# A change to a kernel

A Trainium2 kernel in Tile. Each change is traced through the code before it is run; then its result is given, and at the end why.

## The inputs

From the reference program:

~~~python
kernel_name = 'mk_seq_preln_d1_jaxref_r8_61decb'
_drawn_inputs = setup_inputs
def setup_inputs(seed: int=0):
    np.random.seed(seed)
    _w = jnp.asarray
    def _L0_attn_setup():
        import jax, jax.numpy as jnp
        import numpy as np
        import math
        NH, NKV, D = (32, 8, 128)
        def _alibi_slopes(n):
            cp2 = 2 ** math.floor(math.log2(n))
            base = 2.0 ** (-8.0 / cp2)
            slopes = base ** np.arange(1, cp2 + 1, dtype=np.float32)
            if cp2 != n:
                extra_base = 2.0 ** (-4.0 / cp2)
                extra = extra_base ** np.arange(1, 1 + 2 * (n - cp2), 2, dtype=np.float32)
                slopes = np.concatenate([slopes, extra])
            return slopes.astype(np.float32)
        key = jax.random.key(seed)
        k1, k2, k3 = jax.random.split(key, 3)
        B, S, H = (4, 128, 512)
        qkv_out = NH * D + 2 * NKV * D
        return {'hidden_states': jax.random.normal(k1, (B, S, H), jnp.float32) * 0.02, 'w_qkv': jax.random.normal(k2, (H, qkv_out), jnp.float32) * 0.02, 'w_o': jax.random.normal(k3, (NH * D, H), jnp.float32) * 0.02}
    _L0_attn_in = _L0_attn_setup()
    def _L0_ffn_setup():
        import jax, jax.numpy as jnp
        import numpy as np
        IN_F = 512
        OUT_F = 512
        N_CLUSTERS = 64
        THRESHOLD = 0.01
        TEMPERATURE = 0.1
        BATCH, SEQ = (4, 256)
        key = jax.random.key(seed)
        k1, k2, k3, k4, k5 = jax.random.split(key, 5)
        s = 1.0 / np.sqrt(IN_F)
        return {'input': jax.random.normal(k1, (BATCH, SEQ, IN_F), dtype=jnp.float32), 'weight': jax.random.normal(k2, (OUT_F, IN_F), dtype=jnp.float32) * s, 'bias': jax.random.uniform(k3, (OUT_F,), dtype=jnp.float32, minval=-s, maxval=s), 'centroids': jax.random.normal(k4, (N_CLUSTERS, IN_F), dtype=jnp.float32) * s, 'assignments': jax.random.randint(k5, (OUT_F,), 0, N_CLUSTERS, dtype=jnp.int32)}
    _L0_ffn_in = _L0_ffn_setup()
    _d = {'L0_attn_hidden_states': _L0_attn_in['hidden_states'], 'L0_attn_w_qkv': _L0_attn_in['w_qkv'], 'L0_attn_w_o': _L0_attn_in['w_o'], 'L0_ffn_weight': _L0_ffn_in['weight'], 'L0_ffn_bias': _L0_ffn_in['bias'], 'L0_ffn_centroids': _L0_ffn_in['centroids'], 'L0_ffn_assignments': _L0_ffn_in['assignments']}
    _x0 = _d['L0_attn_hidden_states']
    _d['L0_attn_hidden_states'] = jax.random.normal(jax.random.fold_in(jax.random.key(seed), 1), (8, 256, 512), dtype=_x0.dtype)
    del _x0
    return _d
def setup_inputs(seed=0):
    import zlib
    import numpy as np
    out = dict(_drawn_inputs(seed))
    spreads = {}
    factors = {'L0_ffn_bias': 3.354}
    for name, (base, spread) in spreads.items():
        noise = np.random.default_rng([zlib.crc32(name.encode()), seed]).standard_normal(out[name].shape)
        drawn = base * np.exp(spread * noise) if base else spread * noise
        out[name] = jnp.asarray(drawn.astype(out[name].dtype))
    for name, factor in factors.items():
        out[name] = (out[name] * factor).astype(out[name].dtype)
    return out
~~~

## The kernel

This version passes the check below. Parts that the changes do not touch are left out, as marked.

~~~python
import math
from contextlib import ExitStack
import numpy as np
import concourse.bass as bass
import concourse.bacc as bacc
import concourse.tile as tile
from concourse import mybir
from concourse.bass import ts
from concourse.bass_utils import run_bass_kernel_spmd
from concourse.masks import make_identity
from concourse._compat import with_exitstack
F32 = mybir.dt.float32
# ... lines 13 to 15 left out
AX = mybir.AxisListType
PSUM = bass.MemoryType.PSUM
B, S, H = 8, 256, 512
NH, NKV, D = 32, 8, 128
G = NH // NKV
NCL = 64
P = 128
NC_H = H // P
PT_TOK = 2 * S
NPAIR = B // 2
TPP = PT_TOK // P
NT = B * S // P
EPS = 1e-5
THRESHOLD = 0.01
# ... lines 30 to 35 left out
def sqrt_distances():
    k = np.arange(P)[:, None]
    q = np.arange(S)[None, :]
# ... lines 39 to 41 left out
def block_kernel(
# ... lines 43 to 48 left out
    ffn_bias: bass.AP,
    centroids_t: bass.AP,
# ... lines 51 to 53 left out
):
    nc = tc.nc
    xf = x.flatten_outer_dims()
    of = out.flatten_outer_dims()
    slopes = alibi_slopes(NH)
    ctx.enter_context(tc.manual_schedule())
    const = ctx.enter_context(tc.tile_pool(name="const", bufs=1))
    wpool = ctx.enter_context(tc.tile_pool(name="w", bufs=1))
    work = ctx.enter_context(tc.tile_pool(name="work", bufs=1))
    small = ctx.enter_context(tc.tile_pool(name="small", bufs=4))
    dram = ctx.enter_context(tc.tile_pool(name="dram", bufs=4, space=bass.MemoryType.DRAM))
    p_acc = ctx.enter_context(tc.tile_pool(name="p_acc", bufs=3, space=PSUM))
    p_long = ctx.enter_context(tc.tile_pool(name="p_long", bufs=1, space=PSUM))
    p_sc = ctx.enter_context(tc.tile_pool(name="p_sc", bufs=2, space=PSUM))
    p_tp = ctx.enter_context(tc.tile_pool(name="p_tp", bufs=1, space=PSUM))
    x2_hbm = [dram.tile([PT_TOK, H], F32, tag=f"x2_hbm{p}", name=f"x2_hbm{p}", bufs=1) for p in range(NPAIR - 2)]
    y_hbm = [dram.tile([PT_TOK, H], F32, tag=f"y_hbm{p}", name=f"y_hbm{p}", bufs=1) for p in range(NPAIR - 2)]
    alibi_hbm = [dram.tile([P, G * S], F32, tag=f"al_hbm{kv}", name=f"al_hbm{kv}", bufs=1) for kv in range(NKV)]
    sub = ALU.subtract
    gp, ve = nc.gpsimd.tensor_tensor, nc.vector.tensor_tensor
    def a_side(raw, s1, s2, s4):
        return dict(A11=raw[0], A12=raw[1], A21=raw[2], A22=raw[3], S1=s1, S2=s2, S3=raw[2], S4=s4)
    def b_side(raw, t1, t2, t4):
        return dict(B11=raw[0], B12=raw[1], B21=raw[2], B22=raw[3], T1=t1, T2=t2, T3=raw[1], T4=t4)
    def a_sums(tt, a, which="S1 S2 S3 S4"):
        for s in which.split():
            if callable(a[s]):
                a[s] = a[s]()
            if s == "S1":
                tt(a["S1"], a["A21"], a["A22"], ALU.add)
            elif s == "S2":
                tt(a["S2"], a["S1"], a["A11"], sub)
            elif s == "S3":
                tt(a["S3"], a["A11"], a["A21"], sub)
            else:
                tt(a["S4"], a["A12"], a["S2"], sub)
    def b_sums(tt, b, which="T1 T2 T3 T4"):
        for s in which.split():
# ... lines 92 to 95 left out
            elif s == "T2":
                tt(b["T2"], b["B22"], b["T1"], sub)
            elif s == "T3":
# ... lines 99 to 101 left out
    FACTORS = {1: ("A11", "B11"), 2: ("A12", "B21"), 3: ("S4", "B22"), 4: ("A22", "T4"),
               5: ("S1", "T1"), 6: ("S2", "T2"), 7: ("S3", "T3")}
    def strassen(name, tag, a, b, pairs, c, n):
        ps = {}
        def product(i, bank, first):
            mms = pairs(a[FACTORS[i][0]], b[FACTORS[i][1]])
            for j, (cols, lhsT, rhs) in enumerate(mms):
# ... lines 109 to 112 left out
        def step(i):
            if i in (1, 5):
                pool, t = (p_long, tag) if i == 1 else (p_acc, "acc")
                ps[i] = pool.tile([P, 512], F32, tag=t, name=f"ps_{name}{'ac'[i == 5]}")
            if i in (1, 6, 7, 4):
                product(i, ps[1], i == 1)
                x = c[{1: 0, 6: 1, 7: 3, 4: 2}[i]]
                nc.scalar.copy(x, like(ps[1], x))
            elif i == 2:
                bank = p_acc.tile([P, 512], F32, tag="acc", name=f"ps_{name}b")
                product(2, bank, True)
                nc.vector.tensor_add(c[0], c[0], like(bank, c[0]))
            elif i == 5:
                product(5, ps[5], True)
                nc.vector.tensor_add(c[3], c[3], like(ps[5], c[3]))
            else:
                product(3, ps[5], False)
                nc.vector.tensor_add(c[1], c[1], like(ps[5], c[1]))
        return step
    x2 = {}
    def load_x2(t):
        x2[t] = work.tile([P, H], F32, tag="x2", name=f"x2_{t}", bufs=X2_BUFS)
        nc.sync.dma_start(x2[t], xf[ts(t, P), :])
    xn_sb = {}
    wv, wk, wq, wo = {}, {}, {}, {}
    HH = H // 2
    def load_wv(p, half, behind=None):
        w = wpool.tile([P, NC_H, 512], F32, tag="wv", name="wv")
        if behind is not None:
            nc.gpsimd.tensor_copy(w[:, 0, :1], behind[:, 0, :1])
        nc.sync.dma_start(
            w, w_qkv[:, (NH + NKV) * D + half * 512 : (NH + NKV) * D + (half + 1) * 512]
            .rearrange("(c p) n -> p c n", p=P))
        wv[p, half] = [w[:, 2 * k : 2 * k + 2, ts(m, HH)] for m in range(2) for k in range(2)]
    def load_w_ffn():
        w = wpool.tile([P, NC_H, H], F32, tag="wv", name="w_ffn")
        nc.sync.dma_start(w, w_ffn_t.rearrange("(c p) n -> p c n", p=P))
        return w
    def load_wk(p, j):
        w = wpool.tile([P, NC_H, 2 * D], F32, tag="wk", name="wk")
        nc.sync.dma_start(
            w, w_qkv[:, (NH + 2 * j) * D : (NH + 2 * j + 2) * D].rearrange("(c p) n -> p c n", p=P))
        wk[p, j] = [w[:, 2 * k : 2 * k + 2, ts(m, D)] for m in range(2) for k in range(2)]
    def sum_weights(tt, blocks, at, n, which="S1 S2 S3 S4"):
        s = wpool.tile([P, 3, 2, n], F32, tag="e_t", name="e_t")
        blocks[at] = a_side(blocks[at], *(s[:, j] for j in range(3)))
        a_sums(tt, blocks[at], which)
    def load_wq(g):
        kv = g % NKV
        w = wpool.tile([P, NC_H, G * D], F32, tag="wq", name="wq", bufs=2)
        nc.sync.dma_start(
            w, w_qkv[:, kv * G * D : (kv + 1) * G * D].rearrange("(c p) n -> p c n", p=P))
        v = w.rearrange("p (k c) (e m d) -> p k c e m d", k=2, e=2, m=2)
        s = [lambda n=n, b=b: wpool.tile([P, 2, 2, D], F32, tag=f"wq_{n}", name=f"wq_{n}", bufs=b)
             for n, b in (("s1", 2), ("s2", 1), ("s4", 1))]
        wq[g] = a_side([v[:, k, :, :, m, :] for m in range(2) for k in range(2)], *s)
    def load_wo(g):
        kv = g % NKV
        w = wpool.tile([P, 2, 2, 2, HH], F32, tag="wo", name="wo", bufs=2)
        nc.sync.dma_start(
            w.rearrange("p e k n c -> p (e k) (n c)"),
            w_o[kv * G * D : (kv + 1) * G * D, :].rearrange("(h p) n -> p h n", p=P))
        t = [lambda n=n, b=b: wpool.tile([P, 2, HH], F32, tag=f"wo_{n}", name=f"wo_{n}", bufs=b)
             for n, b in (("t1", 2), ("t2", 1), ("t4", 1))]
        wo[g] = b_side([w[:, :, k, n, :] for k in range(2) for n in range(2)], *t)
    for i in range(TPP):
        load_x2(i)
    load_wk(0, 0)
    load_wq(0)
    eps = const.tile([P, 1], F32, name="eps")
    nc.gpsimd.memset(eps, EPS)
    ones = const.tile([P, P], F32, name="ones")
    nc.gpsimd.memset(ones, 1.0)
    ident = const.tile([P, P], F32, name="ident")
    make_identity(nc, ident)
    dist_sb = const.tile([P, S], F32, name="dist_sb")
    nc.gpsimd.dma_start(dist_sb, dist)
    hits_any = const.tile([P, NCL], F32, name="hits_any")
    nc.vector.memset(hits_any, 0.0)
    cent = const.tile([P, NC_H, NCL], F32, name="cent")
    bias_bc = const.tile([P, H], F32, name="bias_bc")
    def norm_stats(*tiles):
        n = len(tiles)
        mv = small.tile([P, 2, 2], F32, tag="mv", name="mv", bufs=2)[:, :n]
        for j, t in enumerate(tiles):
            stats = small.tile([P, 6], F32, tag="stats", name=f"stats_{t}")
# ... lines 199 to 215 stand in the diff
        for c in range(NC_H):
            nc.tensor.transpose(tp[:, ts(c, P)], xn[:, ts(c, P)], ident)
        copy(dst, tp.rearrange("p (c q) -> p c q", c=NC_H))
    xT = {}
    xB = {}
    def norm_tile(p, i, **kw):
        if i == 0:
            xT[p] = work.tile([P, NC_H, PT_TOK], F32, tag="xT", name="xT", bufs=2)
        t = p * TPP + i
        transpose_into(xT[p][:, :, ts(i, P)], xn_sb[t], t, **kw)
    def sum_x(p, which):
        if p in xB:
            b_sums(ve, xB[p], which)
            return
        s = work.tile([P, 3, 2, S], F32, tag="xT_t", name="xT_t")
        xB[p] = b_side([xT[p][:, 2 * k : 2 * k + 2, ts(n, S)] for k in range(2) for n in range(2)],
                       *(s[:, j] for j in range(3)))
        b_sums(ve, xB[p], which)
    kT_sb, qT_sb, v_sb = {}, {}, {}
    def project_v(p, half, i):
        if i == 0:
            v_sb[p, half] = work.tile([P, TPP, 512], F32, tag="v", name="v", bufs=2)
        v = v_sb[p, half]
        return strassen("v", "aw", wv[p, half], xB[p],
                        lambda w, x: [(slice(0, HH), x[:, c, ts(i, P)], w[:, c, :]) for c in range(2)],
                        [v[:, n * 2 + i, ts(m, HH)] for m in range(2) for n in range(2)], HH)
    def project_k(p, j):
        kT = kT_sb[p, j] = work.tile([P, 2, PT_TOK], F32, tag="kT", name="kT", bufs=2)
        return strassen("k", "aw", wk[p, j], xB[p],
                        lambda w, x: [(slice(0, S), w[:, c, :], x[:, c, :]) for c in range(2)],
                        [kT[:, m, ts(n, S)] for m in range(2) for n in range(2)], S)
    def project_q(g):
        qT = qT_sb[g] = work.tile([P, G, PT_TOK], F32, tag="qT", name="qT", bufs=2)
        v = qT.rearrange("p (e m) t -> p e m t", m=2)
        return strassen("q", "aq", wq[g], xB[g // NKV],
                        lambda w, x: [(ts(e, S), w[:, c, e, :], x[:, c, :]) for e in range(2) for c in range(2)],
                        [v[:, :, m, ts(n, S)] for m in range(2) for n in range(2)], 512)
    bias_sb = {}
    def alibi_bias(g):
        p, kv = divmod(g, NKV)
        t = bias_sb[g] = work.tile([P, G, S], F32, tag="alibi", name="alibi", bufs=2)
        if p == 0:
            for h in range(G):
                nc.gpsimd.tensor_scalar(t[:, h, :], dist_sb, -slopes[kv * G + h], None, ALU.mult)
            nc.sync.dma_start(alibi_hbm[kv], t.rearrange("p h q -> p (h q)"))
        else:
# ... lines 262 to 268 stand in the diff
        t0 = bb * S
        bias = bias_sb[g]
        if i == 0:
            s_sb[u] = work.tile([P, K0 + K1], F32, tag="s", name="s", bufs=3)
        s = s_sb[u]
        sc = p_sc.tile([P, 512], F32, tag="sc", name="sc")
        if i < 2:
            hh = 2 * i
            nc.tensor.matmul(sc, lhsT=kT[:, t0 : t0 + P], rhs=qT[:, hh : hh + 2, t0 : t0 + S],
                             start=True, stop=True)
            nc.vector.scalar_tensor_tensor(
                s[:, hh * S : (hh + 2) * S], sc, D ** -0.5,
                bias[:, hh : hh + 2, :].rearrange("p h q -> p (h q)"), ALU.mult, ALU.add)
        else:
            nc.tensor.matmul(sc, lhsT=kT[:, t0 + P : t0 + S], rhs=qT[:, :, t0 + P : t0 + S],
                             start=True, stop=True)
            nc.vector.scalar_tensor_tensor(
                s[:, K0:].rearrange("p (h q) -> p h q", h=G), sc.rearrange("p (h q) -> p h q", h=G),
                D ** -0.5, bias[:, :, :P], ALU.mult, ALU.add)
    def over_keys(s, r, which, op):
        a, b = which * J0, 2 * J0 + which * J1
        first, second = r[:, a : a + J0], r[:, b : b + J1]
        nc.vector.tensor_reduce(first, s[:, :K0].rearrange("p (j q) -> p j q", q=32), AX.X, op, apply_transpose=True)
        nc.vector.tensor_reduce(second, s[:, K0:].rearrange("p (j q) -> p j q", q=32), AX.X, op, apply_transpose=True)
        late = first.rearrange("p (h i) -> p h i", h=G)[:, :, 4:8]
# ... lines 294 to 301 stand in the diff
        for on, a, op in ((has_max, 0, ALU.max), (has_sum, J0, ALU.add)):
            if on:
                nc.vector.tensor_reduce(row[a : a + J0], tp[a : a + J0, :P].rearrange("j (c q) -> j q c", q=32),
                                        AX.X, op)
        if has_sum:
# ... lines 307 to 318 stand in the diff
        if i == 0:
            k0 = s[:, :K0].rearrange("p (h q) -> p h q", h=G)
            gp(k0, k0, mx, sub)
        else:
            k1 = s[:, K0:].rearrange("p (h q) -> p h q", h=G)
            ve(k1, k1, mx[:, :, P:], sub)
    o_sb = {}
    def attend(u, e):
        g, bb = divmod(u, 2)
        p, kv = divmod(g, NKV)
# ... lines 329 to 335 stand in the diff
            o_sb[u] = oT, a_side([oT[:, :, k, m, :] for m in range(2) for k in range(2)],
                                 *(o_s[:, j] for j in range(3)))
        oT = o_sb[u][0]
        hh = 2 * e
        av = p_acc.tile([P, 512], F32, tag="acc", name="av")
        av3 = av.rearrange("p (h q) -> p h q", h=2)
        nc.tensor.matmul(av, lhsT=v[:, i0, vc], rhs=pT[:, hh * S : (hh + 2) * S], start=True, stop=False)
        nc.tensor.matmul(av3[:, :, P:S], lhsT=v[:, i0 + 1, vc],
                         rhs=pT[:, K0 + hh * P : K0 + (hh + 2) * P].rearrange("p (h q) -> p h q", h=2),
                         start=False, stop=True)
# ... lines 346 to 352 stand in the diff
        c11, c12, c21, c22 = (x2[t + m][:, ts(n, HH)] for m in range(2) for n in range(2))
        snap = None if direct else work.tile([P, 3, HH], F32, tag="snap", name="snap")
        ps = {}
        def product(i, bank, first):
            x, y = a[FACTORS[i][0]], b[FACTORS[i][1]]
            for e in range(2):
                nc.tensor.matmul(bank[:, :HH], lhsT=x[:, e, :], rhs=y[:, e, :], start=first and e == 0,
                                 stop=e == 1, skip_group_check=True)
        def step(i):
            if i in (1, 6, 7, 4):
                if i == 1:
                    ps[1] = p_long.tile([P, 512], F32, tag="aw", name="ps_oa")
                product(i, ps[1], i == 1)
                if i == 4:
                    nc.vector.tensor_add(c21, c21, ps[1][:, :HH])
                else:
                    j, c = {1: (0, c11), 6: (1, c12), 7: (2, c22)}[i]
                    if direct:
                        nc.vector.tensor_add(c, c, ps[1][:, :HH])
                        return
                    nc.scalar.copy(snap[:, j], ps[1][:, :HH])
                    late_adds.append((c, snap[:, j]))
            elif i == 2:
                bank = p_acc.tile([P, 512], F32, tag="acc", name="ps_ob")
                product(2, bank, True)
                nc.vector.tensor_add(c11, c11, bank[:, :HH])
            else:
                if i == 5:
                    ps[5] = p_acc.tile([P, 512], F32, tag="acc", name="ps_oc")
                product(i, ps[5], i == 5)
                c = c22 if i == 5 else c12
                nc.vector.tensor_add(c, c, ps[5][:, :HH])
        return step
    def flush_adds():
        for c, s in late_adds:
# ... lines 388 to 399 stand in the diff
            nc.tensor.matmul(lg[:, :NCL], lhsT=xnT[:, c, :], rhs=cent[:, c, :],
                             start=c == 0, stop=c == NC_H - 1)
# ... lines 402 to 408 stand in the diff
    def ffn_dense(t, w_ffn):
        xnT = xnT_sb[t]
        ps = p_acc.tile([P, 512], F32, tag="acc", name="ps_f")
        for c in range(NC_H):
            nc.tensor.matmul(ps, lhsT=xnT[:, c, :], rhs=w_ffn[:, c, :],
                             start=c == 0, stop=c == NC_H - 1)
        y_sb[t] = ps
    def ffn_bias_add(t, y=None):
        if y is None:
            y = work.tile([P, H], F32, tag="y", name="y", bufs=2)
        nc.vector.tensor_add(y, y_sb[t], bias_bc)
        y_sb[t] = y
# ... lines 421 to 431 stand in the diff
        y, qsel = y_sb[t], ffn_sb[t]
        if t in SPLIT:
            nc.vector.tensor_scalar(y, y, qsel, None, ALU.mult)
        else:
            nc.vector.scalar_tensor_tensor(y, y, qsel, x2[t], ALU.mult, ALU.add)
        if p < NPAIR - 2:
            stores.append((y_hbm[p][ts(i, P), :], y))
            stores.append((x2_hbm[p][ts(i, P), :], x2[t]))
    NG = NPAIR * NKV
    NU = 2 * NG
    SPP = 2 * NKV
    onehot = const.tile([NCL, H], F32, name="onehot")
    def load_assignments():
        asg = work.tile([NCL, H], I32, tag="y", name="asg", bufs=2)
        nc.sync.dma_start(asg, assignments.partition_broadcast(NCL))
        return asg
    def onehot_of_columns(asg):
        wrap = work.tile([NCL, H], F32, tag="y", name="wrap", bufs=2)
        nc.vector.tensor_copy(onehot, asg)
        nc.vector.tensor_scalar(wrap, onehot, 0.0, float(NCL), ALU.is_lt, ALU.mult)
        nc.vector.tensor_add(onehot, onehot, wrap)
        nc.vector.tensor_scalar(onehot, onehot, 0.0, float(NCL - 1), ALU.max, ALU.min)
        cid_i = const.tile([NCL, 1], I32, name="cid_i")
        nc.gpsimd.iota(cid_i, pattern=[[0, 1]], base=0, channel_multiplier=1)
# ... lines 456 to 462 stand in the diff
    for i in range(14):
        nc.tensor.matmul(tp1[:, :P], lhsT=ones, rhs=ones, start=True, stop=True)
    found01 = norm_stats(0, 1)
    normalise(found01)
    found23 = norm_stats(2, 3)
    norm_tile(0, 0)
    sum_x(0, "")
# ... lines 470 to 490 stand in the diff
    w_ffn = None
# ... lines 492 to 497 stand in the diff
        p, kv = divmod(g, NKV)
        slot = u % SPP
        own, old, out_ = u < NU, 0 < u <= NU, u >= 2
        more_q, more_p = own and g + 1 < NG, own and p + 1 < NPAIR
        r = small.tile([P, 2 * (J0 + J1)], F32, tag="r", name="r", bufs=2) if own or old else None
        nothing = lambda i: None
        if own:
            scores(u, 0)
            scores(u, 1)
# ... lines 507 to 513 stand in the diff
            e = project_v(p, slot // 8, bb)
        elif own and slot in (3, 7, 11):
            e = project_k(p, (slot + 1) // 4)
        elif more_p and slot == 15:
            e = project_k(p + 1, 0)
        if more_q:
            if bb == 0:
                q = project_q(g + 1)
            qq = q
        ww = {}
        def w(*steps):
            for i in steps:
                if out_:
                    if i == 1:
                        ww[0] = project_out(u - 2)
                    ww[0](i)
        t_ffn = None
# ... lines 531 to 548 stand in the diff
            t_norm = (p + 1) * TPP + 2 * (slot - 10)
        elif own and p > 0 and slot in (2, 4) and p < NPAIR - 1:
# ... lines 551 to 568 stand in the diff
            if old:
                nc.scalar.activation(s_sb[u - 1], s_sb[u - 1], AF.Exp)
        def sum_old():
            if old:
                over_keys(s_sb[u - 1], r, 1, ALU.add)
        alone = NU - 2 <= u < NU
        def rows_max():
            if alone:
                over_quadrants(u, r, True, False)
        def rows():
# ... lines 579 to 586 stand in the diff
                sum_x(p + 1, "T1 T2")
        def av(i):
            if out_:
                attend(u - 2, i)
                if i == 1:
                    a_sums(gp, o_sb[u - 2][1])
        def x(i):
            if more_p and slot in (11, 12):
                norm_tile(p + 1, 2 * (slot - 11) + i)
# ... lines 596 to 618 stand in the diff
        if bb == 0:
            if own and g + 2 < NG:
                load_wq(g + 2)
            if more_q:
                alibi_bias(g + 1)
                a_sums(gp, wq[g + 1], "S4")
            if slot in (2, 6, 10) and own or more_p and slot == 14:
                sum_weights(gp, wk, (p + (slot == 14), (slot + 2) // 4 % 4), D)
        else:
            if own and g + 2 < NG:
                a_sums(gp, wq[g + 2], "S1 S2 S3")
            if own:
                b_sums(gp, wo[g], "T1 T3")
            if more_q:
                load_wo(g + 1)
        if own and slot in (0, 4, 8):
            load_wk(p, slot // 4 + 1)
        if more_p and slot == 12:
            load_wk(p + 1, 0)
        if own and slot == 1 and 0 < p < NPAIR - 1 or u == NU - 6:
            w_ffn = load_w_ffn()
        if own and slot == (6 if 0 < p < NPAIR - 1 else 4):
            load_wv(p, 1)
        if more_p and slot == 10:
            load_wv(p + 1, 0)
        if more_p and slot == 8:
            for i in range(TPP):
                load_x2((p + 1) * TPP + i)
        if u == 2:
            asg = load_assignments()
        if u == NU - 3:
            y_late = work.tile([P, TPP, H], F32, tag="v", name="y_late", bufs=2)
        if u == NU - 1:
            for i, (tag, pool) in enumerate((("xT", work), ("wq", wpool))):
                both = []
                for hbm in (x2_hbm[i], y_hbm[i]):
                    t = pool.tile([P, TPP, H], F32, tag=tag, name=f"back_{tag}", bufs=2)
                    nc.sync.dma_start(t, hbm.rearrange("(i p) h -> p i h", p=P))
                    both.append(t)
# ... lines 658 to 702 stand in the diff
        "w_qkv": np.ascontiguousarray(inputs["L0_attn_w_qkv"]),
        "w_o": np.ascontiguousarray(inputs["L0_attn_w_o"]),
        "w_ffn_t": np.ascontiguousarray(np.asarray(inputs["L0_ffn_weight"]).T),
        "ffn_bias": np.ascontiguousarray(inputs["L0_ffn_bias"]),
        "centroids_t": np.ascontiguousarray(np.asarray(inputs["L0_ffn_centroids"]).T),
        "assignments": np.ascontiguousarray(inputs["L0_ffn_assignments"]),
        "dist": sqrt_distances(),
    }
    nc = bacc.Bacc("TRN2", target_bir_lowering=False, num_devices=1)
    args = [
        nc.dram_tensor(f"in_{name}", a.shape, mybir.dt.from_np(a.dtype), kind="ExternalInput").ap()
        for name, a in arrays.items()
    ]
    args.append(nc.dram_tensor("out_0", (B, S, H), F32, kind="ExternalOutput").ap())
    with tile.TileContext(nc) as tc:
        block_kernel(tc, *args)
    r = run_bass_kernel_spmd(nc, [{f"in_{name}": a for name, a in arrays.items()}], core_ids=[0])
    return r.results[0]["out_0"]
~~~

## The check

Each version is built for the chip and then run in the instruction-level simulator with its race detector on. The run must end, and the outputs must be finite and agree with the reference within bounds. A version can fail by a data race, a semaphore race, a deadlock, NaN or inf, wrong values, a read of memory that it has not written, or a refusal by the build. The simulator fills memory that was never written with NaN and refuses most reads of bytes that still belong to an earlier tile. Tile gives a tile its slot at its first write; tiles of one tag take their slots in the order in which the code first writes them, while other ready work may be reordered; a deadlock over slots is found when the kernel is built.

## Change 1, to the kernel above

~~~diff
--- before.py
+++ after.py
@@ -199,17 +199,24 @@
             nc.vector.bn_stats(stats, x2[t])
             nc.vector.bn_aggr(mv[:, j], stats)
         return mv, tiles
-    def normalise(found, tags=("xn", "xn")):
+    def norm_root(found):
         mv, tiles = found
-        n = len(tiles)
-        rstd = small.tile([P, 2], F32, tag="rstd", name="rstd", bufs=2)[:, :n]
+        rstd = small.tile([P, 2], F32, tag="rstd", name="rstd", bufs=2)[:, : len(tiles)]
         nc.scalar.activation(rstd, mv[:, :, 1], AF.Sqrt, bias=eps)
+        return mv, tiles, rstd
+    def norm_scale(found):
+        mv, tiles, rstd = found
         nc.vector.reciprocal(rstd, rstd)
-        shift = small.tile([P, 2], F32, tag="shift", name="shift", bufs=2)[:, :n]
+        shift = small.tile([P, 2], F32, tag="shift", name="shift", bufs=2)[:, : len(tiles)]
         nc.vector.scalar_tensor_tensor(shift, mv[:, :, 0], -1.0, rstd, ALU.mult, ALU.mult)
+        return tiles, rstd, shift
+    def norm_write(found, tags=("xn", "xn")):
+        tiles, rstd, shift = found
         for j, t in enumerate(tiles):
             xn = xn_sb[t] = work.tile([P, H], F32, tag=tags[j], name=f"xn_{t}", bufs=2)
             nc.scalar.activation(xn, x2[t], AF.Identity, bias=shift[:, j : j + 1], scale=rstd[:, j : j + 1])
+    def normalise(found, tags=("xn", "xn")):
+        norm_write(norm_scale(norm_root(found)), tags)
     def transpose_into(dst, xn, t, tp=None, copy=nc.scalar.copy):
         if tp is None:
             tp = p_tp.tile([P, 512], F32, tag="tp", name=f"tpx_{t}")
@@ -262,7 +269,7 @@
             nc.sync.dma_start(t.rearrange("p h q -> p (h q)"), alibi_hbm[kv])
     K0, K1 = G * S, G * P
     J0, J1 = K0 // 32, K1 // 32
-    s_sb, r_sb, bc_sb = {}, {}, {}
+    s_sb, inv_sb, bc_sb = {}, {}, {}
     def scores(u, i):
         g, bb = divmod(u, 2)
         qT, kT = qT_sb[g], kT_sb[g // NKV, g % NKV // 2][:, g % 2, :]
@@ -294,8 +301,6 @@
         nc.vector.tensor_tensor(late, late, second.rearrange("p (h i) -> p h i", h=G), op)
     def over_quadrants(u, r, has_max, has_sum):
         lo, hi = (0 if has_max else J0), (2 * J0 if has_sum else J0)
-        if not has_max and u >= NU:
-            nc.vector.memset(r[:, :J0], 0.0)
         tp = p_tp.tile([P, 512], F32, tag="tp", name="tp_r")
         nc.tensor.transpose(tp[:hi, :P], r[:, :hi], ident)
         row = small.tile([2 * J0, 32], F32, tag="row", name="row", bufs=2)
@@ -307,12 +312,14 @@
             nc.vector.reciprocal(row[J0:], row[J0:])
         hbm = dram.tile([2 * J0, 32], F32, tag="row_hbm", name="row_hbm")
         nc.sync.dma_start(hbm[lo:hi], row[lo:hi])
-        if u not in bc_sb:
-            bc_sb[u] = work.tile([P, 2, G, S], F32, tag="bc", name="bc")
-        bc = bc_sb[u]
         for on, i in ((has_max, 0), (has_sum, 1)):
             if on:
-                nc.sync.dma_start(bc[:, i].rearrange("p h q -> p (h q)"),
+                if i == 0 or u == 0:
+                    bc_sb[u] = work.tile([P, 2, G, S], F32, tag="bc", name="bc")
+                to = bc_sb[min(u, NU - 1)][:, i if u < NU else 0]
+                if i == 1:
+                    inv_sb[u - 1] = to
+                nc.sync.dma_start(to.rearrange("p h q -> p (h q)"),
                                   hbm[ts(i, J0)].rearrange("j q -> (j q)").partition_broadcast(P))
     def subtract_max(u, i):
         s, mx = s_sb[u], bc_sb[u][:, 0]
@@ -329,7 +336,7 @@
         v = v_sb[p, kv // 4]
         vc = ts(kv % 4, D)
         i0 = bb * 2
-        pT, inv = s_sb[u], bc_sb[u + 1][:, 1]
+        pT, inv = s_sb[u], inv_sb[u]
         if e == 0:
             oT = work.tile([P, 2, 2, 2, P], F32, tag="oT", name="oT")
             o_s = work.tile([P, 3, 2, P], F32, tag="o_s", name="o_s")
@@ -346,7 +353,7 @@
         ve(oT[:, e].rearrange("p k m q -> p k (m q)"), av3, inv[:, hh : hh + 2, :], ALU.mult)
     late_adds = []
     def project_out(u):
-        direct = u >= NU - 2
+        direct = u == NU - 1
         g, bb = divmod(u, 2)
         a, b = o_sb[u][1], wo[g]
         t = g // NKV * TPP + bb * 2
@@ -388,12 +395,12 @@
             gp(c, c, s, ALU.add)
         late_adds.clear()
     y_sb, xnT_sb, stores = {}, {}, []
-    def ffn_transpose(t, tag="xnT", tp=None):
+    def ffn_transpose(t, tag="xnT", **kw):
         xnT_sb[t] = work.tile([P, NC_H, P], F32, tag=tag, name=f"xnT_{tag}")
-        transpose_into(xnT_sb[t], xn_sb[t], t, tp)
+        transpose_into(xnT_sb[t], xn_sb[t], t, **kw)
     ffn_sb = {}
     SPLIT = (1, 2, 3)
-    def ffn_clusters(t):
+    def ffn_logits(t):
         xnT = xnT_sb[t]
         lg = p_sc.tile([P, 512], F32, tag="sc", name="lg")
         for c in range(NC_H):
@@ -402,7 +409,10 @@
         nmax = small.tile([P, 1], F32, tag="cmax", name="cmax")
         nc.vector.tensor_reduce(nmax, lg[:, :NCL], AX.X, ALU.max, negate=True)
         nc.vector.tensor_scalar(nmax, nmax, 1.0 / TEMPERATURE, None, ALU.mult)
-        e = small.tile([P, NCL], F32, tag="e", name="e", bufs=2)
+        ffn_sb[t] = lg, nmax
+    def ffn_exp(t):
+        lg, nmax = ffn_sb[t]
+        e = small.tile([P, NCL], F32, tag="e", name="e", bufs=3)
         esum = small.tile([P, 1], F32, tag="esum", name="esum")
         nc.scalar.activation(e, lg[:, :NCL], AF.Exp, bias=nmax, scale=1.0 / TEMPERATURE, accum_out=esum)
         ffn_sb[t] = e, esum
@@ -421,11 +431,11 @@
     def ffn_hits(t):
         e, esum = ffn_sb[t]
         nc.vector.reciprocal(esum, esum)
-        hits = small.tile([P, NCL], F32, tag="hits", name="hits", bufs=1)
-        nc.vector.tensor_scalar(hits, e, esum, THRESHOLD, ALU.mult, ALU.is_gt)
+        nc.vector.tensor_scalar(e, e, esum, THRESHOLD, ALU.mult, ALU.is_gt)
+        nc.vector.tensor_tensor(hits_any, hits_any, e, ALU.max)
+    def ffn_qsel(t):
         qsel = small.tile([P, 1], F32, tag="qsel", name="qsel")
-        nc.vector.tensor_reduce(qsel, hits, AX.X, ALU.max)
-        nc.vector.tensor_tensor(hits_any, hits_any, hits, ALU.max)
+        nc.vector.tensor_reduce(qsel, ffn_sb[t][0], AX.X, ALU.max)
         ffn_sb[t] = qsel
     def ffn_end(t):
         p, i = divmod(t, TPP)
@@ -456,7 +466,7 @@
         cid = const.tile([NCL, 1], F32, name="cid")
         nc.vector.tensor_copy(cid, cid_i)
         nc.vector.tensor_scalar(onehot, onehot, cid, None, ALU.is_equal)
-    warm = small.tile([P, 1], F32, tag="esum", name="warm")
+    warm = small.tile([P, 1], F32, tag="qsel", name="warm")
     nc.scalar.activation(warm, eps, AF.Sqrt)
     tp1 = p_sc.tile([P, 512], F32, tag="sc", name="tpx_1")
     tp2 = p_sc.tile([P, 512], F32, tag="sc", name="tpx_2")
@@ -470,21 +480,22 @@
     normalise(found23, tags=("y", "y"))
     norm_tile(0, 1, tp=tp1, copy=nc.vector.tensor_copy)
     alibi_bias(0)
-    sum_weights(gp, wk, (0, 0), D)
+    sum_weights(gp, wk, (0, 0), D, "S1")
+    load_wv(0, 0, wk[0, 0]["S1"])
+    a_sums(gp, wk[0, 0], "S2 S3 S4")
     a_sums(gp, wq[0], "S1 S2")
+    load_wq(1)
+    load_wo(0)
+    nc.sync.dma_start(cent, centroids_t.rearrange("(c p) n -> p c n", p=P))
+    nc.sync.dma_start(bias_bc, ffn_bias.partition_broadcast(P))
     k, q = project_k(0, 0), project_q(0)
     k(1)
     norm_tile(0, 2, tp=tp2, copy=nc.vector.tensor_copy)
     k(2)
     norm_tile(0, 3)
-    load_wv(0, 0, wk[0, 0]["S1"])
-    load_wq(1)
-    load_wo(0)
-    nc.sync.dma_start(cent, centroids_t.rearrange("(c p) n -> p c n", p=P))
-    nc.sync.dma_start(bias_bc, ffn_bias.partition_broadcast(P))
     sum_x(0, "T1 T2 T3 T4")
     a_sums(gp, wq[0], "S3 S4")
-    q(1), k(6), q(2), k(7), k(5), k(4), k(3), q(6), q(7), q(5)
+    q(1), q(2), k(6), k(7), k(5), k(4), k(3), q(6), q(7), q(5)
     sum_weights(ve, wv, (0, 0), HH, "S1 S2")
     q(4), q(3)
     a_sums(gp, wq[1], "S1 S2 S3")
@@ -492,6 +503,7 @@
     y_late = None
     back = []
     last = NT - TPP
+    first_late = last - TPP
     found = None
     for u in range(NU + 2):
         g, bb = divmod(u, 2)
@@ -507,7 +519,7 @@
         flush_adds()
         if bb == 0 and g >= 1:
             b_sums(gp, wo[g - 1], "T2 T4")
-        if old:
+        if 0 < u < NU:
             subtract_max(u - 1, 0)
         e, qq = nothing, nothing
         if own and slot in (0, 1, 8, 9):
@@ -531,18 +543,20 @@
         if own and 3 <= slot < 7 and 0 < p < NPAIR - 1:
             t_ffn = (p - 1) * TPP + slot - 3
         if u >= NU - 2:
-            t_ffn = (NPAIR - 2) * TPP + u - (NU - 2)
+            t_ffn = first_late + u - (NU - 2)
         def f(part):
             if t_ffn is not None:
                 if part == 0:
                     ffn_transpose(t_ffn)
                 elif part == 1:
-                    ffn_clusters(t_ffn)
+                    ffn_logits(t_ffn)
+                    ffn_exp(t_ffn)
                     ffn_dense(t_ffn, w_ffn)
                 elif part == 2:
-                    ffn_bias_add(t_ffn, y_late[:, t_ffn % TPP, :] if t_ffn // TPP == NPAIR - 2 else None)
+                    ffn_bias_add(t_ffn, y_late[:, t_ffn % TPP, :] if t_ffn >= first_late else None)
                 else:
                     ffn_hits(t_ffn)
+                    ffn_qsel(t_ffn)
                     ffn_end(t_ffn)
         t_norm = None
         if more_p and slot in (10, 11):
@@ -551,18 +565,18 @@
             t_norm = (p - 1) * TPP + slot - 2
         elif u in (NU - 3, NU - 1):
             t_norm = (NPAIR - 2) * TPP + u - (NU - 3)
-        def stats():
+        def norm(part):
             nonlocal found
             if t_norm is not None:
-                found = norm_stats(t_norm, t_norm + 1)
+                found = (lambda _: norm_root(norm_stats(t_norm, t_norm + 1)), norm_scale, norm_write)[part](found)
         def max_and_old():
-            if own:
-                scores(u, 2)
-                over_keys(s_sb[u], r, 0, ALU.max)
+            scores(u, 2)
+            over_keys(s_sb[u], r, 0, ALU.max)
             if old:
                 subtract_max(u - 1, 1)
             if own and slot in (0, 8):
                 a_sums(ve, wv[p, slot // 8], "S3 S4")
+        def more_sums():
             if more_p and slot == 14:
                 sum_x(p + 1, "T3 T4")
         def exp_old():
@@ -579,8 +593,7 @@
             over_quadrants(u, r, own and not alone, old)
         def behind_rows():
             f(3)
-            if t_norm is not None:
-                normalise(found)
+            norm(1)
             if own and (slot == 7 or slot == 15 and more_p):
                 sum_weights(ve, wv, (p, 1) if slot == 7 else (p + 1, 0), HH, "S1 S2")
             if more_p and slot == 13:
@@ -596,23 +609,34 @@
         if u == 4:
             onehot_of_columns(asg)
         if bb == 0 and own:
-            qq(1), e(1), max_and_old(), e(2), f(0), av(0), e(6), exp_old(), av(1), rows_max(), f(1), e(7), qq(2)
-            f(2), stats(), e(5), e(4), qq(6), e(3), x(0), w(1), x(1), sum_old(), w(5, 6), qq(7), w(2)
+            qq(1), e(1), max_and_old(), e(2), f(0), av(0), e(6), exp_old(), av(1), more_sums(), rows_max(), f(1), e(7), qq(2)
+            f(2), norm(0), e(5), e(4), qq(6), e(3), x(0), w(1), x(1), sum_old(), w(5, 6), qq(7), w(2)
             rows() if old else over_quadrants(u, r, True, False)
-            behind_rows(), w(7, 3, 4)
+            behind_rows(), w(7, 3), norm(2), w(4)
+        elif u < NU - 1:
+            e(1), qq(4), e(2), max_and_old(), f(0), e(6), av(0), exp_old(), e(7), av(1), f(1), e(5), qq(5)
+            f(2), norm(0), e(4), e(3), x(0), w(1), x(1), sum_old(), w(5, 6), qq(3), w(2)
+            rows(), behind_rows(), w(7, 3), norm(2), w(4)
         elif own:
-            e(1), qq(4), e(2), max_and_old(), f(0), e(6), av(0), exp_old(), e(7), av(1), rows_max(), f(1), e(5), qq(5)
-            f(2), stats(), e(4), e(3), x(0), w(1), x(1), sum_old(), w(5, 6), qq(3), w(2)
-            rows(), behind_rows(), w(7, 3, 4)
+            max_and_old(), f(0), av(0), exp_old(), av(1), rows_max(), f(1)
+            f(2), norm(0), w(1), sum_old(), w(5, 6, 2)
+            rows(), subtract_max(u, 0), subtract_max(u, 1)
+            f(3), norm(1), w(7)
+            nc.scalar.activation(s_sb[u], s_sb[u], AF.Exp)
+            w(3), norm(2), w(4)
         elif bb == 0:
-            max_and_old(), exp_old(), f(0), av(0), av(1), w(1, 2), sum_old(), f(1), rows(), f(2), f(3), w(6, 5, 3, 7, 4)
+            sum_old(), f(0), av(0), av(1), rows(), f(1), w(1, 5), f(2), w(6, 2, 7, 3, 4), f(3)
+        else:
+            av(0), f(0), av(1), f(1)
             normalise(norm_stats(last, last + 1), tags=("y", "y"))
-        else:
-            f(0), f(1), av(0), av(1), f(2), f(3)
+            w(1), f(2), w(2, 5, 6)
             ffn_transpose(last)
-            w(1, 2, 6, 5, 3)
-            found = norm_stats(last + 2)
-            w(7, 4)
+            w(3)
+            found = norm_root(norm_stats(last + 2))
+            w(7)
+            ffn_logits(last)
+            w(4)
+            f(3)
         for dst, src in stores:
             nc.sync.dma_start(dst, src)
         stores.clear()
@@ -658,45 +682,61 @@
                 back.append(both)
             y_last = [work.tile([P, 2, H], F32, tag=tag, name=f"y_{tag}", bufs=2) for tag in ("kT", "alibi")]
     y_of = lambda i: y_last[i // 2][:, i % 2, :]
-    ffn_clusters(last), ffn_dense(last, w_ffn)
-    normalise(found)
+    norm_write(norm_scale(found))
+    ffn_dense(last, w_ffn)
     ffn_transpose(last + 1, "snap")
     normalise(norm_stats(last + 3))
-    ffn_bias_add(last, y_of(0)), ffn_hits(last)
-    ffn_clusters(last + 1), ffn_dense(last + 1, w_ffn)
-    ffn_transpose(last + 2)
-    ffn_end(last)
-    tp = p_acc.tile([P, 512], F32, tag="acc", name="tpx_late")
-    ffn_transpose(last + 3, "o_s", tp)
-    ffn_clusters(last + 2)
-    ffn_bias_add(last + 1, y_of(1)), ffn_hits(last + 1)
-    ffn_clusters(last + 3)
+    ffn_exp(last)
+    ffn_logits(last + 1)
+    ffn_exp(last + 1)
+    ffn_transpose(last + 2, copy=nc.vector.tensor_copy)
+    ffn_dense(last + 1, w_ffn)
+    ffn_transpose(last + 3, "o_s", tp=p_acc.tile([P, 512], F32, tag="acc", name="tpx_late"), copy=nc.vector.tensor_copy)
+    ffn_hits(last), ffn_qsel(last), ffn_bias_add(last, y_of(0))
+    ffn_logits(last + 2)
+    ffn_exp(last + 2)
+    ffn_logits(last + 3)
+    ffn_hits(last + 1)
+    ffn_exp(last + 3)
     ffn_hits(last + 2), ffn_hits(last + 3)
     ffn_dense(last + 2, w_ffn)
     cnt = p_tp.tile([P, 512], F32, tag="tp", name="cnt")
     nc.tensor.matmul(cnt[:NCL, :P], lhsT=hits_any, rhs=ones, start=True, stop=True)
     csel = work.tile([NCL, P], F32, tag="oT", name="csel")
     nc.vector.tensor_scalar(csel, cnt[:NCL, :P], 0.0, None, ALU.is_gt)
-    rsel = p_acc.tile([P, 512], F32, tag="acc", name="rsel")
+    rsel = p_tp.tile([P, 512], F32, tag="tp", name="rsel")
     nc.tensor.matmul(rsel, lhsT=csel, rhs=onehot, start=True, stop=True)
     ffn_dense(last + 3, w_ffn)
+    for i in (2, 3, 1):
+        ffn_qsel(last + i)
+    ffn_bias_add(last + 1, y_of(1))
     rsel_sb = work.tile([P, H], F32, tag="s", name="rsel_sb", bufs=3)
     nc.scalar.copy(rsel_sb, rsel)
+    for i in (2, 3):
+        gp_y = y_of(i)
+        nc.gpsimd.tensor_scalar(gp_y, bias_bc, ffn_sb[last + i], None, ALU.mult)
+        gp(gp_y, gp_y, x2[last + i], ALU.add)
     for t in SPLIT:
         xt, yt = back[0][0][:, t, :], back[0][1][:, t, :]
         gp(yt, yt, rsel_sb, ALU.mult)
         gp(xt, xt, yt, ALU.add)
-        nc.sync.dma_start(of[ts(t, P), :], xt)
-    ffn_end(last + 1)
-    for n, t in enumerate(t for t in range(NT) if t not in SPLIT):
+        nc.gpsimd.dma_start(of[ts(t, P), :], xt)
+    n = 0
+    for t in range(NT):
+        if t in SPLIT:
+            continue
         p, i = divmod(t, TPP)
-        xt, yt = (back[p][0][:, i, :], back[p][1][:, i, :]) if p < NPAIR - 2 else (x2[t], y_sb[t])
-        if t == last:
-            ffn_bias_add(last + 3, y_of(3)), ffn_end(last + 3)
-        if n == 2:
-            ffn_bias_add(last + 2, y_of(2)), ffn_end(last + 2)
+        if t >= last + 2:
+            nc.vector.scalar_tensor_tensor(y_of(i), y_sb[t], ffn_sb[t], y_of(i), ALU.mult, ALU.add)
+        elif t >= last:
+            ffn_end(t)
+        if p < NPAIR - 2:
+            xt, yt = back[p][0][:, i, :], back[p][1][:, i, :]
+        else:
+            xt, yt = x2[t], y_of(i) if t >= last else y_sb[t]
         nc.vector.copy_predicated(xt, rsel.bitcast(I32), yt)
-        (nc.sync if t % 2 == 0 else nc.scalar).dma_start(of[ts(t, P), :], xt)
+        (nc.sync if n % 2 == 0 else nc.scalar).dma_start(of[ts(t, P), :], xt)
+        n += 1
 def kernel(**inputs):
     arrays = {
         "x": np.ascontiguousarray(inputs["L0_attn_hidden_states"]),
~~~

### Trace

1. Hunks, in the diff's order.
 - `normalise` is split into `norm_root`, `norm_scale`, `norm_write` (tags rstd, shift, xn).
 - `r_sb` becomes `inv_sb`.
 - `over_quadrants` loses its `memset(r[:, :J0], 0.0)`. The `bc` tile (bufs=1) is now allocated per max pass, and the sums of u=NU go to `bc_sb[NU-1][:, 0]`.
 - `attend` reads `inv_sb[u]`.
 - `direct` becomes `u == NU - 1`.
 - `ffn_clusters` is split into logits and exp (lg in p_sc, `e` bufs=3). `ffn_hits` works in place and `ffn_qsel` is separate.
 - `warm` moves to tag qsel.
 - In the prologue, `load_wv`, `load_wq(1)`, `load_wo(0)` and q(2) come earlier.
 - The loop schedules are rewritten: u=NU-1 gets its own branch, and u=NU drops `max_and_old` and `exp_old`.
 - In the tail, rsel moves to p_tp, the final adds are reordered, and gpsimd `tensor_scalar` and DMAs are added.

2. Constants: NG = 4·8 = 32, NU = 64, K0 = 1024, K1 = 512, J0 = 32, J1 = 16. `r` is [P, 96], tag "r", bufs=2. NT = 16, last = 12, first_late = 8.

3. Norm split. `norm(0)`, `norm(1)`, `norm(2)` are called in that order in every branch where `t_norm` is set. `norm(1)` is inside `behind_rows` for u < 63 and explicit at u=63. At u=63, t_norm = 10, and all three parts appear. At u=65, `found = norm_root(norm_stats(last + 2))` comes after w(1), w(2, 5, 6), w(3). Those complete c11 and c12 of x2[14]; w(7) and w(4) touch only x2[15]. This closes.

4. `bc` slots: can the single buffer deadlock?
 - u=0 allocates bc_sb[0] and fills half 0. u=1 allocates bc_sb[1], fills both halves, and sets inv_sb[0].
 - u=62: `rows_max()` allocates bc_sb[62] after `subtract_max(61, 0)`, `subtract_max(61, 1)` and av(0), av(1) of unit 60, which are the last readers of bc_sb[61]. `rows()` then writes half 1 and sets inv_sb[61].
 - u=63: the allocation of bc_sb[63] follows the readers of bc_sb[62]: `subtract_max(62, ·)` and attend(61).
 - u=64: `to = bc_sb[63][:, 0]` overwrites the max half after `subtract_max(63, 0)` and `(63, 1)`, which were issued at u=63. attend(62) reads half 1 and attend(63) reads half 0. The tracked dependencies order these.
 No cycle is found.

5. The removed memset: which calls have `has_max` False and `has_sum` True?
 - There `lo` = 32 and `hi` = 2·J0 = 64, and `nc.tensor.transpose(tp[:hi, :P], r[:, :hi], ident)` reads columns 0..63 of `r`. The line is unchanged, so it also reads columns 0..31, which the call does not need.
 - u=62 and u=63: `rows()` passes `own and not alone` = False. Earlier in the same trip `max_and_old()` ran `over_keys(s_sb[u], r, 0, ALU.max)`. With a = 0 and b = 64 it writes columns 0..31 and 64..79, so columns 0..31 hold this tile's data. These trips close.

6. u=64: `own` is False and `old` is True, since 0 < 64 <= 64, so a fresh `r` is created.
 - The branch is `sum_old(), f(0), av(0), av(1), rows(), ...`. `sum_old` calls `over_keys(s_sb[63], r, 1, ALU.add)` with a = 32 and b = 80, which writes columns 32..63 and 80..95. `late` is a slice of `first`, hence also inside 32..63.
 - `rows()` is only `over_quadrants(u, r, own and not alone, old)`, so (64, r, False, True). The transpose reads r[:, 0:64].
 - Who writes r[:, 0:32] of this tile? `max_and_old` is not called at u=64, and `rows_max` does nothing because `alone` is False. The deleted line was the only writer: its condition `not has_max and u >= NU` names exactly this trip.
 - The slot: "r" has two buffers and every trip from 0 to 64 makes one tile, so this tile follows one from an earlier trip. Columns 0..31 still hold that tile's maxima, and the new tile never claimed them by a write.
 - The transpose therefore reads 32 columns × 4 bytes = 128 bytes per partition that still belong to an earlier tile. The simulator refuses most such reads.

7. Would the values have mattered? In `in.T @ identity`, column i of `r` reaches only row i of tp. Rows 0..31 are not used, because the reduce runs only with `a = J0`, and `hbm[lo:hi]` starts at 32. The arithmetic would have come out right, so the fault lies in the read itself. It is on every schedule, since no instruction writes those bytes for this tile.

8. Prologue. `load_wv(0, 0, wk[0, 0]["S1"])` needs S1, and `sum_weights(gp, wk, (0, 0), D, "S1")` precedes it. S2, S3, S4 follow on gpsimd before k(6), k(7), k(4) use them. `e_t` (one buffer) is taken again by `sum_weights(ve, wv, ...)` after k(3), the last k step. q(2) uses raw A12 and B21, and c[0] was copied by q(1). This closes.

9. `direct` for unit 62: the snaps are appended at u=64 and `flush_adds()` runs at the start of u=65, before `normalise(norm_stats(last, last + 1), ...)` reads x2[12] and x2[13]. `snap` is reused by `ffn_transpose(last + 1, "snap")` only later. This closes.

10. Tail buffers.
 - lg has two banks: logits(14) follows exp(12), and logits(15) follows exp(13).
 - `e` has three: exp(15) follows qsel(12), which frees one. esum has four buffers for four tiles.
 - acc has three: dense(12), dense(13), tpx_late. dense(14) follows `ffn_bias_add(last, ...)`, and dense(15) can take tpx_late's slot, freed by its vector copy.
 - rsel in the one p_tp bank follows cnt, whose only reader is csel.
 No deadlock shows.

11. Tail operands. The gpsimd `tensor_scalar` reads bias_bc and a [P, 1] qsel and writes y_last, all SBUF; the Trainium skill's PSUM page bars GpSimd from PSUM, and nothing here is there. `scalar_tensor_tensor(y_of(i), y_sb[t], ...)` has one PSUM input, y_sb[t], within VectorE's limit of one. It gives q·ps + (q·bias + x2), the intended sum. `ffn_qsel` runs for 13, 14, 15 before use. This closes.

12. Weighing. No build refusal or slot cycle appeared in the printed lines, and the other reorderings close. The one fault is in step 6: at u=64 the transpose reads `r[:, :32]`, which only the deleted memset wrote, in a slot an earlier `r` tile used. It is met whatever the timing, before any output is stored. The forecast is a refused read of another tile's bytes.

Verdict before the run: it reads memory that it has not written, or goes out of bounds (chance of passing: 6 in 100).

### Result

The version passed the check. It also gave the right result on a Trainium2 chip.

## Why change 1 passed

A near version deadlocked:

~~~text
DeadlockException: Deadlock detected!
Tile e_8600 (needed by I-8602, InstActivation from kernel.py::417) is waiting for a slot of tag 'e' (without tag= or offset=, a tile's tag is its name) of pool 'small' (bufs=3); all of that tag's slots are held by e_8548, e_8559, e_8589.
If the tiles on a line above must be live at the same time, raise bufs= for their tag or give some of them another tag.
  line 757, in kernel: with tile.TileContext(nc) as tc:
~~~

From that version to this one:

~~~diff
--- before.py
+++ after.py
@@ -693,11 +693,11 @@
     ffn_dense(last + 1, w_ffn)
     ffn_transpose(last + 3, "o_s", tp=p_acc.tile([P, 512], F32, tag="acc", name="tpx_late"), copy=nc.vector.tensor_copy)
+    ffn_hits(last), ffn_qsel(last), ffn_bias_add(last, y_of(0))
     ffn_logits(last + 2)
     ffn_exp(last + 2)
     ffn_logits(last + 3)
+    ffn_hits(last + 1)
     ffn_exp(last + 3)
-    ffn_bias_add(last, y_of(0))
-    for i in range(4):
-        ffn_hits(last + i)
+    ffn_hits(last + 2), ffn_hits(last + 3)
     ffn_dense(last + 2, w_ffn)
     cnt = p_tp.tile([P, 512], F32, tag="tp", name="cnt")
@@ -708,5 +708,5 @@
     nc.tensor.matmul(rsel, lhsT=csel, rhs=onehot, start=True, stop=True)
     ffn_dense(last + 3, w_ffn)
-    for i in range(4):
+    for i in (2, 3, 1):
         ffn_qsel(last + i)
     ffn_bias_add(last + 1, y_of(1))
~~~

The tightest place in the tail is tag `e`: `bufs=3`, while the four late tiles each write one in `ffn_exp`. Since `ffn_hits` now works in place, an `e` lives until `ffn_qsel` reads it. The passing code writes `ffn_hits(last), ffn_qsel(last), ffn_bias_add(last, y_of(0))` before `ffn_exp(last + 3)`, so the first slot is free when the fourth `e` needs it.

The near version wrote all four `ffn_hits` after `ffn_exp(last + 3)` and all four `ffn_qsel` later still. Its message says `e_8600`, needed by an `InstActivation`, waits while `e_8548`, `e_8559` and `e_8589` hold all three slots. Likely these are the late exps: the fourth waits for `ffn_qsel(last)`, which stands on VectorE behind `ffn_hits(last + 3)`, which needs the fourth exp. The rule, three slots against four live tiles, comes from the code and the message.

The dropped memset is harmless to the values: at u=64 columns 0 to 31 of `r` reach only rows 0 to 31 of `tp`, while the reduce starts at `J0` and `hbm[lo:hi]` at 32. The Trainium skill gives the transpose as `in.T @ identity`.

The trace in hindsight. Step 6 went wrong. It found rightly that at u=64 nothing writes `r[:, :J0]` ("the new tile never claimed them by a write"), then assumed that the simulator refuses the transpose's read of them, though the check refuses most such reads, not all. The run refused nothing.

Likely this read, the data operand of a TensorE transpose, is not among the "most reads of bytes that still belong to an earlier tile" that the simulator refuses; no run isolates this. With two slots the u=64 tile takes one that an earlier tile used, and every trip from 1 to 63 writes all 96 columns with maxima and sums, so no NaN fill was there either.

Step 7 had already shown that the contents cannot reach an output; step 12 should have weighed that the simulator refuses most such reads, not all, and asked whether the transpose's read is one of them. Step 10 stated the deciding order, "exp(15) follows qsel(12), which frees one", correctly. The close of step 7, that the fault lies in the read itself on every schedule, falls with step 6, and so does the forecast of step 12. Step 8 misnames one reader: by `FACTORS`, S4 goes into k(3), while k(4) takes A22 and T4; the order it checks still holds. The other steps hold on recount.

To carry over. When a change lengthens a tile's life by working in place, count the tiles of its tag alive at each new allocation, and where they fill all its slots, check that the last reader of one of them does not wait for the new tile, through the written order of its engine or otherwise. When a memset of part of a reused tile is dropped, ask which instruction reads the old bytes before calling the read refused, and ask apart from that what the old slot holds and whether the result uses it.
